# A change to a kernel

A Trainium2 kernel in Tile. Each change is traced through the code before it is run; then its result is given, and at the end why.

## The inputs

The reference program's inputs, by name, type and shape:

~~~text
x: float32 [4, 256, 256]
itok_BxS_13_99985: int32 [4, 256]
ctx_2048: float32 [4, 256, 256]
itok_BxS_0_1023: int32 [4, 256]
mask_BxSx4224_bf0: bool [4, 256, 528]
L0_ffn_gate_w: float32 [256, 768]
L0_ffn_up_w: float32 [256, 768]
L0_ffn_down_w: float32 [768, 256]
L0_ffn_gate_scale: float32 [768]
L0_ffn_up_scale: float32 [768]
L0_ffn_down_scale: float32 [256]
L1_ffn_w1: float32 [704, 256]
L1_ffn_w2: float32 [256, 704]
L1_ffn_w3: float32 [704, 256]
L2_xattn_wq: float32 [256, 256]
L2_xattn_wk: float32 [256, 256]
L2_xattn_wv: float32 [256, 256]
L2_xattn_wo: float32 [256, 256]
L2_ffn_gate_w: float32 [1024, 256]
L2_ffn_gate_b: float32 [1024]
L2_ffn_val_w: float32 [1024, 256]
L2_ffn_val_b: float32 [1024]
L2_ffn_out_w: float32 [256, 1024]
L2_ffn_out_b: float32 [256]
L3_xattn_W_kvc: float32 [256, 64]
L3_xattn_W_dq: float32 [256, 96]
L3_xattn_W_uq: float32 [96, 2048]
L3_xattn_W_qr: float32 [96, 1024]
L3_xattn_W_uk: float32 [64, 2048]
L3_xattn_W_kr: float32 [64, 64]
L3_xattn_W_uv: float32 [64, 2048]
L3_xattn_W_o: float32 [2048, 256]
L3_ffn_gate_w: float32 [256, 64]
L3_ffn_gate_proj_w: float32 [64, 256, 96]
L3_ffn_up_proj_w: float32 [64, 256, 96]
L3_ffn_down_proj_w: float32 [64, 96, 256]
~~~

## The kernel

This version passes the check below. Parts that the changes do not touch are left out, as marked.

~~~python
from contextlib import ExitStack
import numpy as np
import concourse.bacc as bacc
import concourse.bass as bass
import concourse.tile as tile
from concourse import mybir
from concourse._compat import with_exitstack
from concourse.bass_utils import run_bass_kernel_spmd
from concourse.masks import make_identity
F32 = mybir.dt.float32
BF16 = mybir.dt.bfloat16
I32 = mybir.dt.int32
AF = mybir.ActivationFunctionType
ALU = mybir.AluOpType
AX = mybir.AxisListType
P = 128
B, S, D = 4, 256, 256
NTOK = B * S
NT = NTOK // P
CH = 512
NCH = NTOK // CH
TPC = CH // P
LN_EPS = 1e-5
QEPS = 1e-5
ROUND = 1.5 * 2.0**23
# ... lines 26 to 30 left out
H3, HD3, R3, QC3, KVC3, LOOKBACK = 16, 128, 64, 96, 64, 8
NEG = 1e30
E3, I3, K3 = 64, 96, 8
GU_GROUP, DN_GROUP = 4, 8
CAP = 192
RPP = 2 * CAP // P
NROWS = E3 * CAP
NPAIR = NTOK * K3
HW = D + 2
def chunks_of(n):
    return [(i, min(P, n - i)) for i in range(0, n, P)]
@with_exitstack
def model(ctx: ExitStack, tc: tile.TileContext, a: dict, out: bass.AP):
    nc = tc.nc
    PSUM = bass.MemoryType.PSUM
    const = ctx.enter_context(tc.tile_pool(name="const", bufs=1))
    psum = ctx.enter_context(tc.tile_pool(name="psum", bufs=2, space=PSUM))
    small = ctx.enter_context(tc.tile_pool(name="small", bufs=6))
    before_experts = ExitStack()
    stage = before_experts.enter_context(tc.tile_pool(name="stage", bufs=8))
    acts = before_experts.enter_context(tc.tile_pool(name="acts", bufs=2))
    dram = ctx.enter_context(tc.tile_pool(name="dram", bufs=1, space=bass.MemoryType.DRAM))
    def ps_mm(shape, name):
        return psum.tile(shape, F32, tag="mm", name=name, bufs=4)
    def ps_tp(shape, name, dtype=F32):
        return psum.tile(shape, dtype, tag="tp", name=name, bufs=2)
    def ps_acc(shape, name):
        return psum.tile(shape, F32, tag="acc", name=name, bufs=2)
    def staged(parts, cols, name):
        t = stage.tile([P, K3 * HW], F32, tag="stg", name=name)
        return t[:parts, :cols]
    def act2(shape, name, dtype=F32):
        return acts.tile(shape, dtype, tag="act2", name=name, bufs=12)
    def act4(shape, name):
        return acts.tile(shape, F32, tag="act4", name=name, bufs=8)
    def scal(n, name):
        return small.tile([P, n], F32, tag=f"s{n}", name=name)
    xb = [const.tile([P, 2, D], F32, tag=f"x{b}", name=f"x{b}") for b in range(B)]
    def x_t(t):
        return xb[t // 2][:, t % 2, :]
    for b in range(B):
        nc.sync.dma_start(xb[b], a["x"][b].rearrange("(h p) d -> p h d", p=P))
    ctxT = const.tile([P, 2, NTOK], F32, tag="ctxT", name="ctxT")
    nc.scalar.dma_start(ctxT, a["ctxT"].rearrange("(c p) r -> p c r", p=P))
    ids = const.tile([P, 2 * NT], I32, tag="ids", name="ids")
    nc.sync.dma_start(ids, a["ids"])
    ident = const.tile([P, P], F32, tag="ident", name="ident")
    make_identity(nc, ident)
    identb = const.tile([P, P], BF16, tag="identb", name="identb")
    nc.vector.tensor_copy(identb, ident)
    ones = const.tile([P, P], F32, tag="ones", name="ones")
    nc.gpsimd.memset(ones, 1.0)
    mhalf = const.tile([P, 1], F32, tag="mhalf", name="mhalf")
# ... lines 84 to 96 left out
    sc0 = const.tile([P, 12], F32, tag="sc0", name="sc0")
    nc.sync.dma_start(sc0, a["w0_scales"])
    def row_bcast(name, n):
        t = const.tile([P, n], F32, tag=name, name=name)
        nc.sync.dma_start(t, a[name].partition_broadcast(P))
        return t
    dsc0 = row_bcast("w0_dscale", D)
    cx = const.tile([P, NT, D], F32, tag="cx", name="cx")
    nc.sync.dma_start(cx, a["ctx"].rearrange("b (h p) d -> p (b h) d", p=P))
    hs = dram.tile([NROWS, HW], F32, tag="hs", name="hs")
    yd = dram.tile([NPAIR, D], F32, tag="yd", name="yd")
    blank = const.tile([P, HW], F32, tag="blank", name="blank")
# ... lines 109 to 114 left out
    nc.sync.dma_start(
        hs[:, :].rearrange("(p j) d -> p j d", p=P),
        blank.unsqueeze(1).to_broadcast([P, NROWS // P, HW]),
    )
    def layernorm(t, pool=None):
        st = small.tile([P, 6], F32, tag="bst", name="bst")
        nc.vector.bn_stats(st, x_t(t))
        mv = scal(2, "mv")
        nc.vector.bn_aggr(mv, st)
        rstd = scal(1, "rstd")
        nc.gpsimd.tensor_scalar(rstd, mv[:, 1:2], LN_EPS, None, ALU.add)
        nc.gpsimd.tensor_tensor(rstd, rstd, mhalf, ALU.pow)
        h = (pool or acts).tile([P, D], F32, tag="h", name="h", bufs=2 if pool else 4)
        nc.vector.tensor_scalar(h, x_t(t), mv[:, 0:1], rstd, ALU.subtract, ALU.mult)
        return h
    def ln_transposed(c):
        hT = act4([P, 2, CH], "hT")
        for k in range(TPC):
            h = layernorm(c * TPC + k)
            tp = ps_tp([P, 2, P], "tp_h")
            for dc in range(2):
                nc.tensor.transpose(tp[:, dc, :], h[:, dc * P : (dc + 1) * P], ident)
            nc.scalar.copy(hT[:, :, k * P : (k + 1) * P], tp)
        return hT
    def add_to_x(t, y):
        nc.vector.tensor_add(x_t(t), y, x_t(t))
    def softmax_rows(e, s, rows, scale):
        nb = scal(rows, "nb")
        nc.vector.tensor_reduce(nb, s, AX.X, ALU.max, negate=True)
        if scale != 1.0:
            nc.gpsimd.tensor_scalar(nb, nb, scale, None, ALU.mult)
        tot = scal(rows, "tot")
        for r in range(rows):
            nc.scalar.activation(
                e[:, r, :], s[:, r, :], AF.Exp, bias=nb[:, r : r + 1], scale=scale,
                accum_out=tot[:, r : r + 1],
            )
        inv = scal(rows, "inv")
        nc.vector.reciprocal(inv, tot)
        for r in range(rows):
            nc.vector.tensor_scalar_mul(e[:, r, :], e[:, r, :], inv[:, r : r + 1])
    def fp8_round(w):
        m = act4(w.shape, "q8")
        nc.vector.tensor_scalar(
            m.bitcast(I32), w.bitcast(I32), 0x7F800000, None, ALU.bitwise_and
        )
        nc.vector.tensor_scalar(m, m, 2.0**-6, 1.5 * 2.0**20, ALU.max, ALU.mult)
        nc.vector.tensor_add(w, w, m)
        nc.vector.tensor_sub(w, w, m)
        nc.vector.tensor_scalar(m, w, 1.1 * 2.0**119, 0.0, ALU.mult, ALU.mult)
        nc.gpsimd.tensor_add(w, w, m)
    def ternary(parts, n_weights, name):
        ab = scal(len(parts), name + "_ab")
        nc.gpsimd.memset(ab, 0.0)
        for k, (w, _) in enumerate(parts):
            nc.vector.tensor_reduce(
                ab[: w.shape[0], k : k + 1], w, AX.X, ALU.add, apply_absolute_value=True
            )
        ps = ps_acc([P, len(parts)], "ps_ab")
        nc.tensor.matmul(ps, ones, ab, start=True, stop=True)
        mean = const.tile([P, 1], F32, tag=name + "_m", name=name + "_m")
        nc.vector.tensor_reduce(mean, ps, AX.X, ALU.add)
        nc.vector.tensor_scalar(mean, mean, 1.0 / n_weights, QEPS, ALU.mult, ALU.max)
        inv = scal(1, name + "_i")
        nc.vector.reciprocal(inv, mean)
        for w, q in parts:
            r = inv[: w.shape[0]]
            nc.vector.tensor_scalar(w, w, r, 1.0, ALU.mult, ALU.min)
            nc.vector.tensor_scalar(w, w, -1.0, ROUND, ALU.max, ALU.add)
            nc.vector.tensor_scalar(q, w, ROUND, None, ALU.subtract)
        return mean
    def quantise(src, n, c_w):
        am = scal(1, "am")
        nc.vector.tensor_reduce(am, src, AX.X, ALU.max, apply_absolute_value=True)
# ... lines 189 to 201 left out
        return q, back
    def transposed_bf16(q, n):
        cs = chunks_of(n)
        tp = ps_tp([P, len(cs), P], "tp_q", BF16)
        qT = act2([P, len(cs), P], "qT", BF16)
        for k, (o, w) in enumerate(cs):
            nc.tensor.transpose(tp[:w, k, :], q[:, o : o + w], identb)
        full = n // P
        nc.scalar.copy(qT[:, :full, :], tp[:, :full, :])
        if n % P:
            nc.scalar.copy(qT[: n % P, full, :], tp[: n % P, full, :])
        return qT
    idf = const.tile([P, 2 * NT], F32, tag="idf", name="idf")
    nc.vector.tensor_copy(idf, ids)
    emask = const.tile([P, E0, NT], F32, tag="emask", name="emask")
    for e in range(E0):
# ... lines 218 to 223 left out
        else:
            below = scal(NT, "below")
            nc.vector.tensor_scalar(below, idf[:, :NT], hi, None, ALU.is_lt)
            nc.vector.scalar_tensor_tensor(m, idf[:, :NT], lo, below, ALU.is_ge, ALU.mult)
    def ctx_rows(dc, b, o, n):
        return ctxT[:, dc, b * S + o : b * S + o + n]
    for c in range(NCH):
        hT = ln_transposed(c)
# ... lines 232 to 275 left out
    for c in range(NCH):
        hT = ln_transposed(c)
# ... lines 278 to 291 left out
        for k in range(TPC):
# ... lines 293 to 298 left out
            ys = acts.tile([P, D], F32, tag="ys", name="ys", bufs=2)
            nc.vector.tensor_mul(ys, y, dsc0)
            nc.gpsimd.tensor_add(x_t(c * TPC + k), ys, x_t(c * TPC + k))
    q1 = [const.tile([P, 2 * I1], BF16, tag=f"q1{k}", name=f"q1{k}") for k in range(2)]
    q12 = const.tile([P, 6 * D], BF16, tag="q12", name="q12")
# ... lines 304 to 375 left out
        for k, (_, w) in enumerate(cs):
# ... lines 377 to 381 left out
    q2 = [const.tile([P, 2 * I2], BF16, tag=f"q2{k}", name=f"q2{k}") for k in range(3)]
    mean2 = [ternary([(st2[k], q2[k])], I2 * D, f"t2{k}") for k in range(3)]
    w3 = {}
    for name, cols in (("w3_kvc", KVC3), ("w3_dq", QC3)):
        w3[name] = const.tile([P, 2, cols], F32, tag=name, name=name)
        nc.sync.dma_start(w3[name], a[name].rearrange("(c p) e -> p c e", p=P))
    for name in ("w3_kr", "w3_krot"):
        w3[name] = const.tile([KVC3, R3], F32, tag=name, name=name)
        nc.sync.dma_start(w3[name], a[name])
    rope = const.tile([P, 2, S], F32, tag="rope", name="rope")
    nc.sync.dma_start(rope[KVC3:, :, :], a["rope"])
    wq3 = staged(QC3, H3 * P, "wq3").rearrange("c (h k) -> c h k", h=H3)
    nc.sync.dma_start(wq3[:, :, KVC3:], a["w3_qr"].rearrange("c (h r) -> c h r", h=H3))
    wrot3 = const.tile([QC3, H3, R3], F32, tag="wrot3", name="wrot3")
    nc.sync.dma_start(wrot3, a["w3_qrot"].rearrange("c (h r) -> c h r", h=H3))
    uqT = staged(P, H3 * QC3, "w3_uqT").rearrange("p (h c) -> p h c", h=H3)
    nc.sync.dma_start(uqT, a["w3_uqT"])
    kv_st = staged(P, 2 * H3 * KVC3, "w3_ukvT")
# ... lines 400 to 410 left out
    gate3 = const.tile([P, 2, E3], F32, tag="gate3", name="gate3")
    nc.sync.dma_start(gate3, a["w3_gate"].rearrange("(c p) e -> p c e", p=P))
    for c in range(NCH):
        hT = ln_transposed(c)
# ... lines 415 to 436 left out
        for bb in range(CH // S):
# ... lines 438 to 473 left out
    for t in range(NT):
# ... lines 475 to 500 left out
        ys = acts.tile([P, D], F32, tag="ys", name="ys", bufs=2)
        nc.vector.scalar_tensor_tensor(ys, y, ko, b2o, ALU.mult, ALU.add)
        nc.gpsimd.tensor_add(x_t(t), ys, x_t(t))
    for g in range(2):
        ps = ps_mm([QC3, 8, KVC3], "ps_A")
# ... lines 506 to 509 left out
        nc.vector.tensor_copy(wq3[:, g * 8 : (g + 1) * 8, :KVC3], ps)
    bo3 = staged(P, H3 // 2 * D, "bo3").rearrange("p (h e) -> p h e", h=H3 // 2)
    for hp in range(H3 // 2):
        ps = ps_acc([P, D], "ps_B")
        for k in range(2):
# ... lines 515 to 518 left out
            )
        nc.scalar.copy(bo3[:, hp, :], ps)
    kcat = const.tile([P, NTOK], F32, tag="kcat", name="kcat")
    kvc = const.tile([P, NT, KVC3], F32, tag="kvc", name="kvc")
    lat, rot = slice(0, KVC3), slice(KVC3, P)
    def rotated(dst, raw, turned):
        parts = []
        for k, src in enumerate((raw, turned)):
            t = act2([P, CH // S, S], "rt")
            nc.vector.tensor_mul(
                t[rot],
                src[rot, :].rearrange("p (b s) -> p b s", s=S),
                rope[rot, k, :].unsqueeze(1).to_broadcast([R3, CH // S, S]),
            )
            parts.append(t)
        nc.gpsimd.tensor_add(dst.rearrange("p (b s) -> p b s", s=S), parts[0][rot], parts[1][rot])
    for c in range(NCH):
        cols = slice(c * CH, (c + 1) * CH)
        ps = ps_mm([P, CH], "ps_kv")
        for dc in range(2):
            nc.tensor.matmul(
                ps[lat, :], w3["w3_kvc"][:, dc, :], ctxT[:, dc, cols], start=dc == 0, stop=dc == 1
            )
        nc.scalar.copy(kcat[lat, cols], ps[lat, :])
        raw, turned = ps_mm([P, CH], "ps_kr"), ps_mm([P, CH], "ps_kt")
        nc.tensor.matmul(raw[rot, :], w3["w3_kr"], kcat[lat, cols], start=True, stop=True)
        nc.tensor.matmul(turned[rot, :], w3["w3_krot"], kcat[lat, cols], start=True, stop=True)
        rotated(kcat[rot, cols], raw, turned)
    for t in range(NT):
        ps = ps_acc([P, KVC3], "ps_kvc")
        for dc in range(2):
            nc.tensor.matmul(
                ps, ctxT[:, dc, t * P : (t + 1) * P], w3["w3_kvc"][:, dc, :],
                start=dc == 0, stop=dc == 1,
            )
        nc.vector.tensor_copy(kvc[:, t, :], ps)
    kpos_i = const.tile([P, S], I32, tag="kpos_i", name="kpos_i")
    nc.gpsimd.iota(kpos_i, pattern=[[1, S]], base=0, channel_multiplier=0)
    kpos = const.tile([P, S], F32, tag="kpos", name="kpos")
    nc.vector.tensor_copy(kpos, kpos_i)
    wmask = staged(P, NT * S, "wmask").rearrange("p (t k) -> p t k", t=NT)
    for t in range(NT):
        d = acts.tile([P, S], F32, tag="ys", name="d", bufs=2)
        nc.vector.tensor_scalar(d, kpos, idf[:, NT + t : NT + t + 1], None, ALU.subtract)
        m = wmask[:, t, :]
        nc.vector.tensor_scalar(m, d, 0.0, None, ALU.is_le)
        nc.vector.scalar_tensor_tensor(m, d, float(-LOOKBACK), m, ALU.is_ge, ALU.mult)
        nc.vector.tensor_scalar(m, m, 1.0, NEG, ALU.subtract, ALU.mult)
    for c in range(NCH):
        hT = ln_transposed(c)
        ps = ps_mm([QC3, CH], "ps_qc")
        for dc in range(2):
            nc.tensor.matmul(
                ps, w3["w3_dq"][:, dc, :], hT[:, dc, :], start=dc == 0, stop=dc == 1
            )
        qc = act2([QC3, CH], "qc")
        nc.scalar.copy(qc, ps)
        uT = [act4([P, 2, CH], "uT") for _ in range(H3 // 4)]
        for hd in range(H3):
            raw, turned = ps_mm([P, CH], "ps_q"), ps_mm([P, CH], "ps_qt")
            nc.tensor.matmul(raw, wq3[:, hd, :], qc, start=True, stop=True)
            nc.tensor.matmul(turned[rot, :], wrot3[:, hd, :], qc, start=True, stop=True)
            qcat = act2([P, CH], "qcat")
            nc.scalar.copy(qcat[lat, :], raw[lat, :])
            rotated(qcat[rot, :], raw, turned)
            ur = slice((hd % 2) * KVC3, (hd % 2 + 1) * KVC3)
            for bb in range(CH // S):
                b, o = c * (CH // S) + bb, bb * S
                s = ps_mm([P, 2, S], "ps_s3")
                for qt in range(2):
                    nc.tensor.matmul(
                        s[:, qt, :], qcat[:, o + qt * P : o + (qt + 1) * P],
                        kcat[:, b * S : (b + 1) * S], start=True, stop=True,
                    )
                e = act2([P, 2, S], "e3")
                nc.vector.scalar_tensor_tensor(
                    e, s, (HD3 + R3) ** -0.5, wmask[:, 2 * b : 2 * b + 2, :], ALU.mult, ALU.add
                )
                softmax_rows(e, e, 2, 1.0)
                tp = ps_tp([P, 2, S], "tp_e3")
                for kc in range(2):
                    for qt in range(2):
                        nc.tensor.transpose(
                            tp[:, kc, qt * P : (qt + 1) * P], e[:, qt, kc * P : (kc + 1) * P], ident
                        )
                eT = act2([P, 2, S], "eT3")
                nc.scalar.copy(eT, tp)
                pu = ps_acc([P, S], "ps_u3")
                for kc in range(2):
                    nc.tensor.matmul(
                        pu[ur, :], kvc[:, 2 * b + kc, :], eT[:, kc, :], start=kc == 0, stop=kc == 1
                    )
                nc.scalar.copy(uT[hd // 4][ur, hd // 2 % 2, o : o + S], pu[ur, :])
        for k in range(TPC):
            y = ps_acc([P, D], "ps_y")
            for hp in range(H3 // 2):
                nc.tensor.matmul(
                    y, uT[hp // 2][:, hp % 2, k * P : (k + 1) * P], bo3[:, hp, :],
                    start=hp == 0, stop=hp == H3 // 2 - 1,
                )
            add_to_x(c * TPC + k, y)
    tri = const.tile([P, P], BF16, tag="tri", name="tri")
# ... lines 621 to 623 left out
        channel_multiplier=-1,
    )
    onesb = const.tile([P, P], BF16, tag="onesb", name="onesb")
    nc.gpsimd.memset(onesb, 1.0)
    first_i = const.tile([P, E3], I32, tag="first_i", name="first_i")
    nc.gpsimd.iota(first_i, pattern=[[-CAP, E3]], base=NROWS, channel_multiplier=0)
    first = const.tile([P, E3], F32, tag="first", name="first")
    nc.vector.tensor_copy(first, first_i)
    sel = const.tile([P, NT, E3], BF16, tag="sel", name="sel")
    rwo = const.tile([P, NT, E3], F32, tag="rwo", name="rwo")
    slots = const.tile([P, NT, K3], I32, tag="slots", name="slots")
    over = const.tile([P, NT], F32, tag="over", name="over")
    puts = []
    for c in range(NCH):
        hT = act4([P, 2, CH], "hT")
        for k in range(TPC):
            t = c * TPC + k
            h = layernorm(t)
            tp = ps_tp([P, 2, P], "tp_h")
            for dc in range(2):
                nc.tensor.transpose(tp[:, dc, :], h[:, dc * P : (dc + 1) * P], ident)
            nc.scalar.copy(hT[:, :, k * P : (k + 1) * P], tp)
            ps = ps_acc([P, E3], "ps_l")
            for dc in range(2):
                nc.tensor.matmul(
                    ps, hT[:, dc, k * P : (k + 1) * P], gate3[:, dc, :],
                    start=dc == 0, stop=dc == 1,
                )
            lg = acts.tile([P, E3], F32, tag="lg", name="lg", bufs=2)
            nc.vector.tensor_copy(lg, ps)
            top = scal(K3, "top")
            nc.vector.max(top, lg)
            rest = acts.tile([P, E3], F32, tag="rest", name="rest", bufs=2)
            nc.vector.match_replace(rest, top, lg, -3.0e38)
            nc.vector.tensor_tensor(sel[:, t, :], rest, lg, ALU.not_equal)
            pos = ps_acc([P, E3], "ps_pos")
            for u in range(t + 1):
                nc.tensor.matmul(
                    pos, onesb if u < t else tri, sel[:, u, :], start=u == 0, stop=u == t
                )
            ok = acts.tile([P, E3], F32, tag="ok", name="ok", bufs=2)
            nc.vector.scalar_tensor_tensor(ok, pos, float(CAP), sel[:, t, :], ALU.is_lt, ALU.mult)
            v = acts.tile([P, E3], F32, tag="v", name="v", bufs=2)
            nc.vector.tensor_sub(v, first, pos)
            nc.vector.tensor_mul(v, v, ok)
            v8 = scal(K3, "v8")
# ... lines 670 to 673 left out
            nb = scal(1, "nb1")
            nc.vector.tensor_scalar(nb, top[:, 0:1], -1.0, None, ALU.mult)
            nc.scalar.activation(lg, lg, AF.Exp, bias=nb)
            nc.vector.tensor_mul(lg, lg, sel[:, t, :])
            tot = scal(1, "tot1")
            nc.vector.tensor_reduce(tot, lg, AX.X, ALU.add)
            nc.vector.reciprocal(tot, tot)
            nc.vector.tensor_scalar_mul(lg, lg, tot)
            nc.vector.tensor_mul(ok, lg, ok)
            nc.vector.tensor_sub(rwo[:, t, :], lg, ok)
            nc.vector.tensor_reduce(over[:, t : t + 1], rwo[:, t, :], AX.X, ALU.max)
            eq = act2([P, K3, E3], "eq")
# ... lines 686 to 688 left out
            )
            nc.vector.tensor_mul(eq, eq, ok.unsqueeze(1).to_broadcast([P, K3, E3]))
            hx = staged(P, K3 * HW, "hx").rearrange("p (j d) -> p j d", j=K3)
            nc.gpsimd.iota(
                hx[:, :, D : D + 1].bitcast(I32), pattern=[[1, K3], [0, 1]], base=t * P * K3,
                channel_multiplier=K3,
            )
            nc.scalar.copy(hx[:, :, :D], h.unsqueeze(1).to_broadcast([P, K3, D]))
            nc.vector.tensor_reduce(hx[:, :, D + 1], eq, AX.X, ALU.add)
            for j in range(K3):
                put = nc.gpsimd.indirect_dma_start(
                    out=hs[:, :],
                    out_offset=bass.IndirectOffsetOnAxis(ap=slots[:, t, j : j + 1], axis=0),
                    in_=hx[:, j, :], in_offset=None, bounds_check=NROWS - 1, oob_is_err=False,
                )
                tc.declare_no_dep(put.ins, group="put", reason="distinct rows")
                tc.add_to_no_dep_group("put", put.ins)
                puts.append(put.ins)
    before_experts.close()
    moe = ctx.enter_context(tc.tile_pool(name="moe", bufs=2, reuse_waits="tile"))
    def moe_tile(shape, tag, bufs):
        return moe.tile(shape, F32, tag=tag, name=tag, bufs=bufs)
    backs = []
    for p in range(E3 // 2):
# ... lines 713 to 719 left out
        rows = slice(e * CAP, (e + 2) * CAP)
        hb = moe_tile([P, RPP, HW], "hb", 4)
        ld = nc.sync.dma_start(
            hb.rearrange("p j d -> p (j d)"), hs[rows, :].rearrange("(p j) d -> p (j d)", p=P)
        )
        for put in puts:
            tc.add_manual_dep(
                ld.ins, put.name,
                mybir.DependencyInfo(mybir.DependencyClass.Sync, mybir.DependencyReason.DATA),
                reason="the table is whole",
            )
        hbT = moe_tile([P, 2, RPP, P], "hbT", 2)
        for dc in range(2):
# ... lines 733 to 736 left out
        pg, pu = ps_mm([I3, 2, RPP, P // 2], "ps_g3"), ps_mm([I3, 2, RPP, P // 2], "ps_u3")
        for k, ps in enumerate((pg, pu)):
# ... lines 739 to 775 left out
    ps = ps_acc([P, NT], "ps_over")
    nc.tensor.matmul(ps, ones, over, start=True, stop=True)
    left = scal(1, "left")
    nc.vector.tensor_reduce(left, ps, AX.X, ALU.add)
    left_i = small.tile([P, 1], I32, tag="left_i", name="left_i", bufs=1)
    nc.vector.tensor_scalar(left_i, left, 0.0, None, ALU.is_gt)
    rv = nc.values_load(left_i[0:1, 0:1], min_val=0, max_val=1)
    with tc.If(rv > 0):
        hTs = [moe_tile([P, 2, CH], "hT_left", 2) for _ in range(NCH)]
        for t in range(NT):
            h = layernorm(t, moe)
            tp = ps_tp([P, 2, P], "tp_h")
            for dc in range(2):
                nc.tensor.transpose(tp[:, dc, :], h[:, dc * P : (dc + 1) * P], ident)
# ... lines 790 to 813 left out
    for t in range(NT):
        gat = moe_tile([P, K3, D], "gat", 3)
        ld = nc.sync.dma_start(
            gat, yd[t * P * K3 : (t + 1) * P * K3, :].rearrange("(p j) d -> p j d", p=P)
        )
        for back in backs:
            tc.add_manual_dep(
# ... lines 821 to 832 left out
    finish(nc, xb, out)
def finish(nc, xb, out):
    for b in range(B):
        nc.sync.dma_start(out[b].rearrange("(h p) d -> p h d", p=P), xb[b])
def rope_tables():
    half = R3 // 2
    inv = (1.0 / np.float32(10000.0) ** (np.arange(half, dtype=np.float32) / np.float32(half)))
    ang = np.arange(S, dtype=np.float32)[None, :] * inv.astype(np.float32)[:, None]
    cos, sin = np.cos(ang), np.sin(ang)
    return np.stack(
        [np.concatenate([cos, cos]), np.concatenate([-sin, sin])], axis=1
    ).astype(np.float32)
def halves_swapped(w, n):
    r, c = w.shape
    return w.reshape(r, c // n, 2, n // 2)[:, :, ::-1].reshape(r, c)
def by_head_transposed(w, n_heads):
    return w.reshape(w.shape[0], n_heads, -1).transpose(2, 1, 0)
def laid_out(i):
    by_tile = lambda v: v.reshape(NT, P).T
    cols = lambda v: v.reshape(-1, P).T
    gu = np.stack([i["L3_ffn_gate_proj_w"], i["L3_ffn_up_proj_w"]])
    arrays = {
# ... lines 855 to 878 left out
        "w3_kr": i["L3_xattn_W_kr"],
        "w3_krot": halves_swapped(i["L3_xattn_W_kr"], R3),
        "w3_qr": i["L3_xattn_W_qr"],
        "w3_qrot": halves_swapped(i["L3_xattn_W_qr"], R3),
        "w3_uqT": by_head_transposed(i["L3_xattn_W_uq"], H3),
        "w3_ukT": by_head_transposed(i["L3_xattn_W_uk"], H3),
        "w3_uvT": by_head_transposed(i["L3_xattn_W_uv"], H3),
# ... lines 886 to 892 left out
def kernel(**inputs):
# ... lines 894 to 896 left out
    for name, v in arrays.items():
        in_map[f"in_{name}"] = v
        aps[name] = nc.dram_tensor(
            f"in_{name}", v.shape, mybir.dt.from_np(v.dtype), kind="ExternalInput"
        ).ap()
    out = nc.dram_tensor("out", (B, S, D), F32, kind="ExternalOutput").ap()
# ... lines 903 to 907 left out
~~~

## The check

Each version is built for the chip and then run in the instruction-level simulator with its race detector on. The run must end, and the outputs must be finite and agree with the reference within bounds. A version can fail by a data race, a semaphore race, a deadlock, NaN or inf, wrong values, a read of memory that it has not written, or a refusal by the build. The simulator fills memory that was never written with NaN and refuses most reads of bytes that still belong to an earlier tile. Tile gives a tile its slot at its first write; tiles of one tag take their slots in the order in which the code first writes them, while other ready work may be reordered; a deadlock over slots is found when the kernel is built.

## Change 1, to the kernel above

~~~diff
--- before.py
+++ after.py
@@ -1,4 +1,5 @@
 from contextlib import ExitStack
+from functools import partial
 import numpy as np
 import concourse.bacc as bacc
 import concourse.bass as bass
@@ -31,6 +32,7 @@
 H3, HD3, R3, QC3, KVC3, LOOKBACK = 16, 128, 64, 96, 64, 8
 NEG = 1e30
 E3, I3, K3 = 64, 96, 8
+ORDERED = {mybir.EngineType.PE, mybir.EngineType.DVE, mybir.EngineType.Activation}
 GU_GROUP, DN_GROUP = 4, 8
 CAP = 192
 RPP = 2 * CAP // P
@@ -48,7 +50,8 @@
     small = ctx.enter_context(tc.tile_pool(name="small", bufs=6))
     before_experts = ExitStack()
     stage = before_experts.enter_context(tc.tile_pool(name="stage", bufs=8))
-    acts = before_experts.enter_context(tc.tile_pool(name="acts", bufs=2))
+    before_attention = before_experts.enter_context(ExitStack())
+    acts = before_attention.enter_context(tc.tile_pool(name="acts", bufs=2))
     dram = ctx.enter_context(tc.tile_pool(name="dram", bufs=1, space=bass.MemoryType.DRAM))
     def ps_mm(shape, name):
         return psum.tile(shape, F32, tag="mm", name=name, bufs=4)
@@ -382,18 +385,24 @@
     q2 = [const.tile([P, 2 * I2], BF16, tag=f"q2{k}", name=f"q2{k}") for k in range(3)]
     mean2 = [ternary([(st2[k], q2[k])], I2 * D, f"t2{k}") for k in range(3)]
     w3 = {}
-    for name, cols in (("w3_kvc", KVC3), ("w3_dq", QC3)):
-        w3[name] = const.tile([P, 2, cols], F32, tag=name, name=name)
-        nc.sync.dma_start(w3[name], a[name].rearrange("(c p) e -> p c e", p=P))
+    w3["w3_dq"] = const.tile([P, 2, QC3], F32, tag="w3_dq", name="w3_dq")
+    nc.sync.dma_start(w3["w3_dq"], a["w3_dq"].rearrange("(c p) e -> p c e", p=P))
+    w3["w3_kvc"] = const.tile([P, 2, 2, KVC3], F32, tag="w3_kvc", name="w3_kvc")
+    for i in range(2):
+        nc.sync.dma_start(
+            w3["w3_kvc"][:, :, i, :], a["w3_kvc"].rearrange("(c p) e -> p c e", p=P)
+        )
     for name in ("w3_kr", "w3_krot"):
-        w3[name] = const.tile([KVC3, R3], F32, tag=name, name=name)
-        nc.sync.dma_start(w3[name], a[name])
+        w3[name] = const.tile([KVC3, 2, R3], F32, tag=name, name=name)
+        for i in range(2):
+            nc.sync.dma_start(w3[name][:, i, :], a[name])
     rope = const.tile([P, 2, S], F32, tag="rope", name="rope")
-    nc.sync.dma_start(rope[KVC3:, :, :], a["rope"])
-    wq3 = staged(QC3, H3 * P, "wq3").rearrange("c (h k) -> c h k", h=H3)
-    nc.sync.dma_start(wq3[:, :, KVC3:], a["w3_qr"].rearrange("c (h r) -> c h r", h=H3))
-    wrot3 = const.tile([QC3, H3, R3], F32, tag="wrot3", name="wrot3")
-    nc.sync.dma_start(wrot3, a["w3_qrot"].rearrange("c (h r) -> c h r", h=H3))
+    for i in range(2):
+        nc.sync.dma_start(rope[i * R3 : (i + 1) * R3, :, :], a["rope"])
+    wq3 = staged(QC3, 2 * H3 * R3, "wq3").rearrange("c (k h) -> c k h", k=2)
+    nc.sync.dma_start(wq3[:, 1, :], a["w3_qr"])
+    wrot3 = const.tile([QC3, H3 * R3], F32, tag="wrot3", name="wrot3")
+    nc.sync.dma_start(wrot3, a["w3_qrot"])
     uqT = staged(P, H3 * QC3, "w3_uqT").rearrange("p (h c) -> p h c", h=H3)
     nc.sync.dma_start(uqT, a["w3_uqT"])
     kv_st = staged(P, 2 * H3 * KVC3, "w3_ukvT")
@@ -507,7 +516,7 @@
             nc.tensor.matmul(
                 ps[:, k, :], uqT[:, g * 8 + k, :], ukT[:, g * 8 + k, :], start=True, stop=True
             )
-        nc.vector.tensor_copy(wq3[:, g * 8 : (g + 1) * 8, :KVC3], ps)
+        nc.vector.tensor_copy(wq3[:, 0, g * CH : (g + 1) * CH], ps)
     bo3 = staged(P, H3 // 2 * D, "bo3").rearrange("p (h e) -> p h e", h=H3 // 2)
     for hp in range(H3 // 2):
         ps = ps_acc([P, D], "ps_B")
@@ -518,105 +527,68 @@
                 start=True, stop=True,
             )
         nc.scalar.copy(bo3[:, hp, :], ps)
-    kcat = const.tile([P, NTOK], F32, tag="kcat", name="kcat")
-    kvc = const.tile([P, NT, KVC3], F32, tag="kvc", name="kvc")
-    lat, rot = slice(0, KVC3), slice(KVC3, P)
-    def rotated(dst, raw, turned):
-        parts = []
-        for k, src in enumerate((raw, turned)):
-            t = act2([P, CH // S, S], "rt")
-            nc.vector.tensor_mul(
-                t[rot],
-                src[rot, :].rearrange("p (b s) -> p b s", s=S),
-                rope[rot, k, :].unsqueeze(1).to_broadcast([R3, CH // S, S]),
-            )
-            parts.append(t)
-        nc.gpsimd.tensor_add(dst.rearrange("p (b s) -> p b s", s=S), parts[0][rot], parts[1][rot])
+    keys3 = staged(P, 2 * NTOK, "keys3").rearrange("p (i s) -> p i s", i=2)
+    kvc = const.tile([P, NT, KVC3 + 1], F32, tag="kvc", name="kvc")
+    lower, upper = slice(0, KVC3), slice(KVC3, P)
+    def latent(dst, ps):
+        nc.scalar.copy(dst[lower, 0], ps[lower])
+        nc.scalar.copy(dst[upper, 1], ps[upper])
+    def turn(ps, k, pool, tag, bufs):
+        t = pool.tile([P, 2, S], F32, tag=tag, name="rt", bufs=bufs)
+        nc.vector.tensor_mul(t, ps, rope[:, k, :].unsqueeze(1).to_broadcast([P, 2, S]))
+        return t
+    def rotated(dst, parts):
+        nc.gpsimd.tensor_add(dst[lower, 1], parts[0][lower], parts[1][lower])
+        nc.gpsimd.tensor_add(dst[upper, 0], parts[0][upper], parts[1][upper])
     for c in range(NCH):
         cols = slice(c * CH, (c + 1) * CH)
         ps = ps_mm([P, CH], "ps_kv")
         for dc in range(2):
             nc.tensor.matmul(
-                ps[lat, :], w3["w3_kvc"][:, dc, :], ctxT[:, dc, cols], start=dc == 0, stop=dc == 1
-            )
-        nc.scalar.copy(kcat[lat, cols], ps[lat, :])
-        raw, turned = ps_mm([P, CH], "ps_kr"), ps_mm([P, CH], "ps_kt")
-        nc.tensor.matmul(raw[rot, :], w3["w3_kr"], kcat[lat, cols], start=True, stop=True)
-        nc.tensor.matmul(turned[rot, :], w3["w3_krot"], kcat[lat, cols], start=True, stop=True)
-        rotated(kcat[rot, cols], raw, turned)
+                ps, w3["w3_kvc"][:, dc].rearrange("p i e -> p (i e)"), ctxT[:, dc, cols],
+                start=dc == 0, stop=dc == 1,
+            )
+        latent(keys3[:, :, cols], ps)
+        raw, turned = ps_mm([P, 2, S], "ps_kr"), ps_mm([P, 2, S], "ps_kt")
+        for ps, w in ((raw, w3["w3_kr"]), (turned, w3["w3_krot"])):
+            nc.tensor.matmul(
+                ps, w.rearrange("p i e -> p (i e)"), keys3[lower, 0, cols], start=True, stop=True
+            )
+        rotated(
+            keys3[:, :, cols].rearrange("p i (b s) -> p i b s", b=2),
+            [turn(ps, k, acts, "act2", 12) for k, ps in enumerate((raw, turned))],
+        )
     for t in range(NT):
         ps = ps_acc([P, KVC3], "ps_kvc")
         for dc in range(2):
             nc.tensor.matmul(
-                ps, ctxT[:, dc, t * P : (t + 1) * P], w3["w3_kvc"][:, dc, :],
+                ps, ctxT[:, dc, t * P : (t + 1) * P], w3["w3_kvc"][:, dc, 0, :],
                 start=dc == 0, stop=dc == 1,
             )
-        nc.vector.tensor_copy(kvc[:, t, :], ps)
+        nc.vector.tensor_copy(kvc[:, t, :KVC3], ps)
+    nc.gpsimd.memset(kvc[:, :, KVC3 :], 1.0)
     kpos_i = const.tile([P, S], I32, tag="kpos_i", name="kpos_i")
     nc.gpsimd.iota(kpos_i, pattern=[[1, S]], base=0, channel_multiplier=0)
     kpos = const.tile([P, S], F32, tag="kpos", name="kpos")
     nc.vector.tensor_copy(kpos, kpos_i)
-    wmask = staged(P, NT * S, "wmask").rearrange("p (t k) -> p t k", t=NT)
+    seg = idf[:, NT:]
+    wmask = const.tile([P, NT, S], BF16, tag="wmask", name="wmask")
     for t in range(NT):
         d = acts.tile([P, S], F32, tag="ys", name="d", bufs=2)
-        nc.vector.tensor_scalar(d, kpos, idf[:, NT + t : NT + t + 1], None, ALU.subtract)
-        m = wmask[:, t, :]
+        nc.vector.tensor_scalar(d, kpos, seg[:, t : t + 1], None, ALU.subtract)
+        m = act2([P, S], "m3")
         nc.vector.tensor_scalar(m, d, 0.0, None, ALU.is_le)
         nc.vector.scalar_tensor_tensor(m, d, float(-LOOKBACK), m, ALU.is_ge, ALU.mult)
-        nc.vector.tensor_scalar(m, m, 1.0, NEG, ALU.subtract, ALU.mult)
-    for c in range(NCH):
-        hT = ln_transposed(c)
-        ps = ps_mm([QC3, CH], "ps_qc")
-        for dc in range(2):
-            nc.tensor.matmul(
-                ps, w3["w3_dq"][:, dc, :], hT[:, dc, :], start=dc == 0, stop=dc == 1
-            )
-        qc = act2([QC3, CH], "qc")
-        nc.scalar.copy(qc, ps)
-        uT = [act4([P, 2, CH], "uT") for _ in range(H3 // 4)]
-        for hd in range(H3):
-            raw, turned = ps_mm([P, CH], "ps_q"), ps_mm([P, CH], "ps_qt")
-            nc.tensor.matmul(raw, wq3[:, hd, :], qc, start=True, stop=True)
-            nc.tensor.matmul(turned[rot, :], wrot3[:, hd, :], qc, start=True, stop=True)
-            qcat = act2([P, CH], "qcat")
-            nc.scalar.copy(qcat[lat, :], raw[lat, :])
-            rotated(qcat[rot, :], raw, turned)
-            ur = slice((hd % 2) * KVC3, (hd % 2 + 1) * KVC3)
-            for bb in range(CH // S):
-                b, o = c * (CH // S) + bb, bb * S
-                s = ps_mm([P, 2, S], "ps_s3")
-                for qt in range(2):
-                    nc.tensor.matmul(
-                        s[:, qt, :], qcat[:, o + qt * P : o + (qt + 1) * P],
-                        kcat[:, b * S : (b + 1) * S], start=True, stop=True,
-                    )
-                e = act2([P, 2, S], "e3")
-                nc.vector.scalar_tensor_tensor(
-                    e, s, (HD3 + R3) ** -0.5, wmask[:, 2 * b : 2 * b + 2, :], ALU.mult, ALU.add
-                )
-                softmax_rows(e, e, 2, 1.0)
-                tp = ps_tp([P, 2, S], "tp_e3")
-                for kc in range(2):
-                    for qt in range(2):
-                        nc.tensor.transpose(
-                            tp[:, kc, qt * P : (qt + 1) * P], e[:, qt, kc * P : (kc + 1) * P], ident
-                        )
-                eT = act2([P, 2, S], "eT3")
-                nc.scalar.copy(eT, tp)
-                pu = ps_acc([P, S], "ps_u3")
-                for kc in range(2):
-                    nc.tensor.matmul(
-                        pu[ur, :], kvc[:, 2 * b + kc, :], eT[:, kc, :], start=kc == 0, stop=kc == 1
-                    )
-                nc.scalar.copy(uT[hd // 4][ur, hd // 2 % 2, o : o + S], pu[ur, :])
-        for k in range(TPC):
-            y = ps_acc([P, D], "ps_y")
-            for hp in range(H3 // 2):
-                nc.tensor.matmul(
-                    y, uT[hp // 2][:, hp % 2, k * P : (k + 1) * P], bo3[:, hp, :],
-                    start=hp == 0, stop=hp == H3 // 2 - 1,
-                )
-            add_to_x(c * TPC + k, y)
+        nc.vector.tensor_scalar(wmask[:, t, :], m, 1.0, NEG, ALU.subtract, ALU.mult)
+    far, below = scal(NT, "far"), scal(NT, "below0")
+    nc.vector.tensor_scalar(below, seg, 0.0, None, ALU.is_lt)
+    nc.vector.scalar_tensor_tensor(far, seg, float(P - 1), below, ALU.is_gt, ALU.add)
+    ps = ps_acc([P, NT], "ps_far")
+    nc.tensor.matmul(ps, ones, far, start=True, stop=True)
+    n_far = scal(1, "n_far")
+    nc.vector.tensor_reduce(n_far, ps, AX.X, ALU.add)
+    far_i = small.tile([P, 1], I32, tag="far_i", name="far_i", bufs=1)
+    nc.vector.tensor_scalar(far_i, n_far, 0.0, None, ALU.is_gt)
     tri = const.tile([P, P], BF16, tag="tri", name="tri")
     nc.gpsimd.memset(tri, 1.0)
     nc.gpsimd.affine_select(
@@ -633,37 +605,176 @@
     rwo = const.tile([P, NT, E3], F32, tag="rwo", name="rwo")
     slots = const.tile([P, NT, K3], I32, tag="slots", name="slots")
     over = const.tile([P, NT], F32, tag="over", name="over")
-    puts = []
-    for c in range(NCH):
-        hT = act4([P, 2, CH], "hT")
-        for k in range(TPC):
-            t = c * TPC + k
-            h = layernorm(t)
-            tp = ps_tp([P, 2, P], "tp_h")
-            for dc in range(2):
-                nc.tensor.transpose(tp[:, dc, :], h[:, dc * P : (dc + 1) * P], ident)
-            nc.scalar.copy(hT[:, :, k * P : (k + 1) * P], tp)
-            ps = ps_acc([P, E3], "ps_l")
+    before_attention.close()
+    att = before_experts.enter_context(tc.tile_pool(name="att", bufs=2))
+    def att_tile(shape, tag, bufs=2):
+        return att.tile(shape, F32, tag=tag, name=tag, bufs=bufs)
+    class Queries:
+        def __init__(self, b):
+            self.b = b
+        def norm(self):
+            self.q = [
+                staged(P, H3 // 2 * S, f"q{i}").rearrange("p (h s) -> p h s", h=H3 // 2)
+                for i in range(2)
+            ]
+            self.h = [layernorm(2 * self.b + k, att) for k in range(2)]
+        def transpose(self):
+            self.hT = att_tile([P, 2, S], "hT")
+            for k, h in enumerate(self.h):
+                nc.scalar.copy(self.hT[:, :, k * P : (k + 1) * P], transposed(h))
+        def down(self):
+            ps = ps_mm([QC3, S], "ps_qc")
             for dc in range(2):
                 nc.tensor.matmul(
-                    ps, hT[:, dc, k * P : (k + 1) * P], gate3[:, dc, :],
-                    start=dc == 0, stop=dc == 1,
-                )
-            lg = acts.tile([P, E3], F32, tag="lg", name="lg", bufs=2)
-            nc.vector.tensor_copy(lg, ps)
+                    ps, w3["w3_dq"][:, dc, :], self.hT[:, dc, :], start=dc == 0, stop=dc == 1
+                )
+            self.qc = att_tile([QC3, S], "qc")
+            nc.scalar.copy(self.qc, ps)
+        def product(self, w, g, name):
+            ps = ps_mm([P, 2, S], name)
+            for k in range(2):
+                hp = 2 * g + k
+                nc.tensor.matmul(
+                    ps[:, k, :], w[:, hp * P : (hp + 1) * P], self.qc, start=True, stop=True
+                )
+            return ps
+        def first(self, g):
+            self.lat, self.raw = self.product(wq3[:, 0], g, "ps_ql"), self.product(wq3[:, 1], g, "ps_qr")
+        def first_out(self, g):
+            for i, r in enumerate((lower, upper)):
+                nc.scalar.copy(self.q[i][r, 2 * g : 2 * g + 2, :], self.lat[r])
+            self.parts = [turn(self.raw, 0, att, "rt", 4)]
+        def second(self, g):
+            self.turned = self.product(wrot3, g, "ps_qt")
+        def second_out(self, g):
+            self.parts.append(turn(self.turned, 1, att, "rt", 4))
+            for i, r in ((1, lower), (0, upper)):
+                nc.gpsimd.tensor_add(
+                    self.q[i][r, 2 * g : 2 * g + 2, :], self.parts[0][r], self.parts[1][r]
+                )
+    def transposed(h):
+        tp = ps_tp([P, 2, P], "tp_h")
+        for dc in range(2):
+            nc.tensor.transpose(tp[:, dc, :], h[:, dc * P : (dc + 1) * P], ident)
+        return tp
+    class Unit:
+        def __init__(self, nk, t, first, n, tail):
+            self.nk, self.t, self.first, self.n, self.tail = nk, t, first, n, tail
+        def scores(self, queries):
+            q = slice(self.t % 2 * P, (self.t % 2 + 1) * P)
+            b, n = self.t // 2, self.nk * P
+            self.s = ps_mm([P, self.n, n], "ps_s3")
+            nc.tensor.matmul(
+                self.s, identb, wmask[:, self.t, :n].unsqueeze(1).to_broadcast([P, self.n, n]),
+                start=True, stop=False,
+            )
+            for k in range(self.n):
+                hd = self.first + k
+                nc.tensor.matmul(
+                    self.s[:, k, :], queries.q[hd % 2][:, hd // 2, q],
+                    keys3[:, hd % 2, b * S : b * S + n], start=False, stop=k == self.n - 1,
+                )
+        def shift(self):
+            shape = [P, self.n, self.nk * P]
+            nm = scal(self.n, "nm")
+            nc.vector.tensor_reduce(nm, self.s, AX.X, ALU.max, negate=True)
+            self.e = att_tile(shape, "e3", 4)
+            nc.vector.tensor_tensor(self.e, self.s, nm.unsqueeze(2).to_broadcast(shape), ALU.add)
+        def exp(self):
+            nc.scalar.activation(self.e, self.e, AF.Exp, scale=(HD3 + R3) ** -0.5)
+        def transpose(self):
+            self.tp = ps_tp([P, self.n, self.nk, P], "tp_e3")
+            for k in range(self.n):
+                for kc in range(self.nk):
+                    nc.tensor.transpose(
+                        self.tp[:, k, kc, :], self.e[:, k, kc * P : (kc + 1) * P], ident
+                    )
+        def evict(self):
+            self.eT = att_tile([P, self.n, self.nk, P], "eT3", 3)
+            nc.scalar.copy(self.eT, self.tp)
+        def values(self):
+            self.u = ps_acc([P, self.n, KVC3 + 1], "ps_u3")
+            for k in range(self.n):
+                for kc in range(self.nk):
+                    nc.tensor.matmul(
+                        self.u[:, k, :], self.eT[:, k, kc, :], kvc[:, self.t // 2 * 2 + kc, :],
+                        start=kc == 0, stop=kc == self.nk - 1,
+                    )
+        def divide(self):
+            if self.first == 0:
+                self.tail.ut = att_tile([P, H3, KVC3], "ut")
+            inv = scal(self.n, "inv3")
+            nc.vector.reciprocal(inv, self.u[:, :, KVC3])
+            nc.vector.tensor_tensor(
+                self.tail.ut[:, self.first : self.first + self.n, :], self.u[:, :, :KVC3],
+                inv.unsqueeze(2).to_broadcast([P, self.n, KVC3]), ALU.mult,
+            )
+    class Tail:
+        def __init__(self, t):
+            self.t = t
+        def transpose(self):
+            self.tp = []
+            for g in range(2):
+                tp = ps_mm([P, 4, P], "tp_u3")
+                for k in range(4):
+                    hp = 4 * g + k
+                    nc.tensor.transpose(
+                        tp[:, k, :],
+                        self.ut[:, 2 * hp : 2 * hp + 2, :].rearrange("p h e -> p (h e)"), ident,
+                    )
+                self.tp.append(tp)
+        def evict(self):
+            self.uT = att_tile([P, H3 // 2, P], "uT")
+            for g, tp in enumerate(self.tp):
+                nc.scalar.copy(self.uT[:, 4 * g : 4 * g + 4, :], tp)
+        def out(self):
+            self.y = ps_mm([P, D], "ps_y")
+            for hp in range(H3 // 2):
+                nc.tensor.matmul(
+                    self.y, self.uT[:, hp, :], bo3[:, hp, :], start=hp == 0, stop=hp == H3 // 2 - 1
+                )
+        def add(self):
+            add_to_x(self.t, self.y)
+            self.h = layernorm(self.t, att)
+        def rows(self):
+            self.hx = att_tile([P, K3, HW], "hx", 1)
+            nc.gpsimd.iota(
+                self.hx[:, :, D : D + 1].bitcast(I32), pattern=[[1, K3], [0, 1]],
+                base=self.t * P * K3, channel_multiplier=K3,
+            )
+            nc.scalar.copy(self.hx[:, :, :D], self.h.unsqueeze(1).to_broadcast([P, K3, D]))
+        def turn(self):
+            self.hT = att_tile([P, 2, P], "hTr")
+            nc.scalar.copy(self.hT, transposed(self.h))
+        def logits(self):
+            self.l = ps_mm([P, E3], "ps_l")
+            for dc in range(2):
+                nc.tensor.matmul(
+                    self.l, self.hT[:, dc, :], gate3[:, dc, :], start=dc == 0, stop=dc == 1
+                )
+        def choose(self):
+            lg = self.lg = att_tile([P, E3], "lg")
+            nc.vector.tensor_copy(lg, self.l)
             top = scal(K3, "top")
             nc.vector.max(top, lg)
-            rest = acts.tile([P, E3], F32, tag="rest", name="rest", bufs=2)
+            rest = att_tile([P, E3], "rest")
             nc.vector.match_replace(rest, top, lg, -3.0e38)
-            nc.vector.tensor_tensor(sel[:, t, :], rest, lg, ALU.not_equal)
-            pos = ps_acc([P, E3], "ps_pos")
-            for u in range(t + 1):
+            nc.vector.tensor_tensor(sel[:, self.t, :], rest, lg, ALU.not_equal)
+            nb = scal(1, "nb1")
+            nc.vector.tensor_scalar(nb, top[:, 0:1], -1.0, None, ALU.mult)
+            nc.scalar.activation(lg, lg, AF.Exp, bias=nb)
+        def count(self):
+            self.pos = ps_mm([P, E3], "ps_pos")
+            for u in range(self.t + 1):
                 nc.tensor.matmul(
-                    pos, onesb if u < t else tri, sel[:, u, :], start=u == 0, stop=u == t
-                )
-            ok = acts.tile([P, E3], F32, tag="ok", name="ok", bufs=2)
+                    self.pos, onesb if u < self.t else tri, sel[:, u, :],
+                    start=u == 0, stop=u == self.t,
+                )
+        def put(self):
+            t, lg, pos = self.t, self.lg, self.pos
+            ok = att_tile([P, E3], "ok")
             nc.vector.scalar_tensor_tensor(ok, pos, float(CAP), sel[:, t, :], ALU.is_lt, ALU.mult)
-            v = acts.tile([P, E3], F32, tag="v", name="v", bufs=2)
+            v = att_tile([P, E3], "v")
             nc.vector.tensor_sub(v, first, pos)
             nc.vector.tensor_mul(v, v, ok)
             v8 = scal(K3, "v8")
@@ -671,39 +782,90 @@
             nc.vector.tensor_scalar(
                 slots[:, t, :], v8, -1.0, float(NROWS), ALU.mult, ALU.add
             )
-            nb = scal(1, "nb1")
-            nc.vector.tensor_scalar(nb, top[:, 0:1], -1.0, None, ALU.mult)
-            nc.scalar.activation(lg, lg, AF.Exp, bias=nb)
             nc.vector.tensor_mul(lg, lg, sel[:, t, :])
             tot = scal(1, "tot1")
             nc.vector.tensor_reduce(tot, lg, AX.X, ALU.add)
             nc.vector.reciprocal(tot, tot)
             nc.vector.tensor_scalar_mul(lg, lg, tot)
             nc.vector.tensor_mul(ok, lg, ok)
-            nc.vector.tensor_sub(rwo[:, t, :], lg, ok)
-            nc.vector.tensor_reduce(over[:, t : t + 1], rwo[:, t, :], AX.X, ALU.max)
-            eq = act2([P, K3, E3], "eq")
+            eq = att_tile([P, K3, E3], "eq")
             nc.vector.tensor_tensor(
                 eq, v.unsqueeze(1).to_broadcast([P, K3, E3]),
                 v8.unsqueeze(2).to_broadcast([P, K3, E3]), ALU.is_equal,
             )
             nc.vector.tensor_mul(eq, eq, ok.unsqueeze(1).to_broadcast([P, K3, E3]))
-            hx = staged(P, K3 * HW, "hx").rearrange("p (j d) -> p j d", j=K3)
-            nc.gpsimd.iota(
-                hx[:, :, D : D + 1].bitcast(I32), pattern=[[1, K3], [0, 1]], base=t * P * K3,
-                channel_multiplier=K3,
-            )
-            nc.scalar.copy(hx[:, :, :D], h.unsqueeze(1).to_broadcast([P, K3, D]))
-            nc.vector.tensor_reduce(hx[:, :, D + 1], eq, AX.X, ALU.add)
+            nc.vector.tensor_reduce(self.hx[:, :, D + 1], eq, AX.X, ALU.add)
+            nc.vector.tensor_sub(rwo[:, t, :], lg, ok)
+            nc.vector.tensor_reduce(over[:, t : t + 1], rwo[:, t, :], AX.X, ALU.max)
             for j in range(K3):
                 put = nc.gpsimd.indirect_dma_start(
                     out=hs[:, :],
                     out_offset=bass.IndirectOffsetOnAxis(ap=slots[:, t, j : j + 1], axis=0),
-                    in_=hx[:, j, :], in_offset=None, bounds_check=NROWS - 1, oob_is_err=False,
+                    in_=self.hx[:, j, :], in_offset=None, bounds_check=NROWS - 1, oob_is_err=False,
                 )
                 tc.declare_no_dep(put.ins, group="put", reason="distinct rows")
                 tc.add_to_no_dep_group("put", put.ins)
-                puts.append(put.ins)
+    def attend(nk, queries):
+        n = 4 // nk
+        upt = H3 // n
+        todo = {}
+        def at(step, slot, f, *args):
+            todo.setdefault((step, slot), []).append(partial(f, *args))
+        for t in range(NT):
+            if t % 2 == 0:
+                b = t // 2
+                if b:
+                    queries = Queries(b)
+                    z = 2 * (b - 1) * upt
+                    at(z - 3, 50, queries.norm)
+                    at(z - 2, 50, queries.transpose)
+                    at(z - 1, 50, queries.down)
+                    for g in range(4):
+                        s = z + g // 2 * upt + g % 2 * upt // 4
+                        at(s, 46, queries.first, g)
+                        at(s, 56, queries.first_out, g)
+                        at(s, 65, queries.second, g)
+                        at(s + 1, 9, queries.second_out, g)
+            tail = Tail(t)
+            for g in range(upt):
+                u = Unit(nk, t, g * n, n, tail)
+                s = t * upt + g
+                at(s - 1, 30, u.scores, queries)
+                at(s, 20, u.shift)
+                at(s, 25, u.exp)
+                at(s + 1, 10, u.transpose)
+                at(s + 1, 15, u.evict)
+                at(s + 1, 40, u.values)
+                at(s + 2, 5, u.divide)
+            s = (t + 1) * upt
+            at(s + 2, 50, tail.transpose)
+            at(s + 2, 55, tail.evict)
+            at(s + 3, 50, tail.out)
+            at(s + 4, 8, tail.add)
+            at(s + 5, 35, tail.turn)
+            at(s + 5, 60, tail.rows)
+            at(s + 6, 35, tail.logits)
+            at(s + 6, 50, tail.choose)
+            at(s + 7, 35, tail.count)
+            at(s + 7, 50, tail.put)
+        with tc.manual_schedule(engines=ORDERED):
+            for key in sorted(todo):
+                for f in todo[key]:
+                    f()
+    queries = Queries(0)
+    queries.norm()
+    queries.transpose()
+    queries.down()
+    for g in range(4):
+        queries.first(g)
+        queries.first_out(g)
+        queries.second(g)
+        queries.second_out(g)
+    rv = nc.values_load(far_i[0:1, 0:1], min_val=0, max_val=1)
+    with tc.If(rv == 0) as cmp:
+        attend(1, queries)
+    with cmp.Else():
+        attend(2, queries)
     before_experts.close()
     moe = ctx.enter_context(tc.tile_pool(name="moe", bufs=2, reuse_waits="tile"))
     def moe_tile(shape, tag, bufs):
@@ -719,15 +881,9 @@
             nc.sync.dma_start(gu, a["w3_gu"][:, e : e + GU_GROUP, :, :])
         rows = slice(e * CAP, (e + 2) * CAP)
         hb = moe_tile([P, RPP, HW], "hb", 4)
-        ld = nc.sync.dma_start(
+        nc.sync.dma_start(
             hb.rearrange("p j d -> p (j d)"), hs[rows, :].rearrange("(p j) d -> p (j d)", p=P)
         )
-        for put in puts:
-            tc.add_manual_dep(
-                ld.ins, put.name,
-                mybir.DependencyInfo(mybir.DependencyClass.Sync, mybir.DependencyReason.DATA),
-                reason="the table is whole",
-            )
         hbT = moe_tile([P, 2, RPP, P], "hbT", 2)
         for dc in range(2):
             tp = ps_tp([P, RPP, P], "tp_hb")
@@ -878,8 +1034,8 @@
         "w3_dq": i["L3_xattn_W_dq"],
         "w3_kr": i["L3_xattn_W_kr"],
         "w3_krot": halves_swapped(i["L3_xattn_W_kr"], R3),
-        "w3_qr": i["L3_xattn_W_qr"],
-        "w3_qrot": halves_swapped(i["L3_xattn_W_qr"], R3),
+        "w3_qr": halves_swapped(i["L3_xattn_W_qr"], 2 * R3),
+        "w3_qrot": halves_swapped(halves_swapped(i["L3_xattn_W_qr"], R3), 2 * R3),
         "w3_uqT": by_head_transposed(i["L3_xattn_W_uq"], H3),
         "w3_ukT": by_head_transposed(i["L3_xattn_W_uk"], H3),
         "w3_uvT": by_head_transposed(i["L3_xattn_W_uv"], H3),
~~~

### Trace

1. Hunks, in order.
- Imports `partial`; `ORDERED` names PE, DVE and Activation, not GpSimd.
- `acts` moves into a nested stack that closes before attention.
- `w3_kvc`, `w3_kr`, `w3_krot` and `rope` are loaded twice; `wq3` becomes [96, 2, 1024]; `wrot3` [96, 1024].
- The `ps_A` copy goes to `wq3[:, 0, g*512:(g+1)*512]`.
- `keys3` (tag "stg") replaces `kcat`; `kvc` gains a ones column; `wmask` becomes const BF16; `far_i` is new.
- New pool `att`; classes `Queries`, `Unit`, `Tail`; `attend` under `tc.If`/`Else` with `manual_schedule`.
- `puts` and the manual dependencies of the `hb` loads are removed.
- Host: heads of `w3_qr` and `w3_qrot` are swapped within pairs.

2. Do the layouts agree? `latent` writes `keys3[lower,0]` and `keys3[upper,1]`; `rotated` writes `[lower,1]` and `[upper,0]`. So key 0 is latent over rope, key 1 rope over latent. In `product`, columns `hp*128` of `wq3[:,0]` hold head 2hp then 2hp+1. `first_out` puts lower into `q[0]` lower (even latent) and upper into `q[1]` upper (odd latent). `halves_swapped(.., 2*R3)` puts the odd head's rope first, so `((1, lower), (0, upper))` completes both. `scores` pairs `q[hd % 2]` with `keys3[:, hd % 2]`; all four quarters are written.

3. Is the score accumulation sound? `s` is [128, 4, 128] or [128, 2, 256], 512 fp32, one bank. The mask matmul has `start=True` over the whole bank; later matmuls have `start=False` and add where the bits are set, as the Trainium skill, "PSUM — Partial Sum Buffer", states. In `values`, u is 4×65 = 260 columns; each k group finishes before the next `start`, which clears bits and keeps data. The scale moved into `Exp` after the max subtraction, giving the same softmax; the ones column gives the sum. With nk=1, `far` = 0 means every seg is in 0..127, so keys from 128 on were masked anyway.

4. Tag "mm", 4 slots, nk=1: upt=4, `scores` of unit s at (s−1,30), last read by `shift` at (s,20). Tail t has s = 4(t+1). Queries b has z = 8(b−1), g at z+0, z+1, z+4, z+5 (`g % 2 * upt // 4` = 1). `second_out` at (s+1,9) frees `turned`.
- Step 6: at 30 nothing was live: `turned` of step 5 was freed at 9, the scores written in step 5 at 20. Scores plus two `tp_u3` at 50: 3, the pair freed at 55.
- Step 7: scores, `ps_qc` (z−1=7), `ps_y` of tail 0: 3.
- Step 8: `add` at 8 frees `ps_y`; scores, lat, raw: 3; then scores and turned.
- Step 10: scores, `ps_l` (35, read by `choose` at 50), tail 1 `tp_u3` pair at 50. Tail 0 was registered first, so `choose` precedes; at worst 4.
- Step 11: scores, `ps_pos`, `ps_y`: 3. Step 15: scores, pos, `ps_qc`, y: 4.
For nk=1 the count never passes 4. For nk=2 (upt=8) g sits at z+0, 2, 8, 10 and tails every 8 steps; at step 10 scores, lat, raw and the `tp_u3` pair make 5 in written order, but `turn` on DVE can free raw without waiting for `evict`.

5. Tags "tp" and "acc", 2 slots each. Unit `transpose` at 10 is evicted at 15; `transposed(h)` is copied in the same call. `u` is written at (s+1,40) and read at (s+2,5), before the next `values`. One live at a time.

6. Tag "h" in `att`, bufs 2. Tail t writes h at (4t+8, 8) and last reads at (4t+9, 60): steps 8–9, 12–13, 16–17. `norm` at z−3 = −3, 5, 13, slot 50; both h read at (z−2, 50). At (5,50) no tail h exists yet. At (13,50) tail 1's h (written at 12,8) is still live, so the second h of Queries 3 needs that slot. It is freed by `turn` (13,35) and `rows` (13,60). The second layernorm's DVE write stands at 50 in DVE order and waits for the ACT copy in `rows` at 60. Is there a cycle?

7. What does that ACT copy wait for? On ACT before it in step 13: `evict`, `exp`, `turn`, then `first_out` only if a query group sits here. Queries 2 has z=8, so g at 8, 9, 12, 13: g=3 is at step 13. `first_out` (13,56) puts two ACT copies of `self.lat`, which depend on PE `first` (13,46) and the q slot, none on DVE after slot 50. Its `turn` is DVE, behind the blocked h write, but ACT does not wait for it. Order check at slot 50 versus 46: `first` precedes. The copy in `rows` needs the `hx` slot, bufs 1, held by tail 0 until `put` at (11,50) and its DMAs, all earlier. The GpSimd `iota` is the first write of hx. GpSimd is outside `ORDERED`; the `rstd` ops need only `bn_aggr`, already issued. ACT reaches `rows`, frees h, DVE goes on. PE between: `first` needs mm slots: scores(13,30), lat, raw, with `turned` freed at 9. No cycle.

8. nk=2: `norm` at −3, 13, 29; tail h live over 12–13, 20–21, 28–29. Steps 13 and 29 show the same pattern, with no query group in them (g at z+0, 2, 8, 10), closed by the same ACT copy.

9. Tag "stg", 8 slots. Live: `wq3`, `bo3`, `keys3`, two q per batch. q of batch b is first written at z and read until step 8b+6; at step 8 batches 1 and 2 plus batch 0? Batch 0's last `scores` is at step 6, so 3+4 = 7 live; q of batch 0 stays allocated across both branches, so it may count until the branch ends: 3+2+4 = 9 at step 8? Batch 1 is written from step 0 and read through step 14; batch 2 is written from step 8. With batch 0 held, that is 9 slots against 8, if its release waits for the `Else` readers.

10. Follow that. Queries(0)'s tiles are written before `tc.If` and read in both branches; a tile is released after all its accessors, and the branch is scheduled as a unit, so the pair cannot return inside the first branch. Then the second q tile of batch 2 has no slot until batch 1 is freed after (14,30). `first_out` (8,56) on ACT would block, while PE `scores` through step 14 need mm slots freed via DVE and `exp` on ACT behind it. That is a cycle over slots, found at build. How the builder releases outer tiles inside a branch is not printed.

11. Removed waits: `hb` loads lose their manual edges to the puts, which are marked `declare_no_dep` only among themselves. The puts now sit inside the conditional block, which does not interleave with later code. Whether its end waits for DMA completion the Trainium skill does not say; the skill's "DMA: Bandwidth & Descriptors" warns that only the completion semaphore orders them. A race on `hs` is possible.

12. Ranking: the "stg" count of 9 against 8 would stop the build first, and follows from tiles live across both branches; the `hs` race comes later and is only possible. Forecast: deadlock over slots.

Verdict before the run: it deadlocks (chance of passing: 40 in 100).

### Result

The version deadlocked.

~~~text
DeadlockException: Deadlock detected!
Tile hx_4531 (needed by I-4532, InstIota from kernel.py::741) is waiting for a slot of tag 'hx' (without tag= or offset=, a tile's tag is its name) of pool 'att' (bufs=1); all of that tag's slots are held by hx_4273.
Tile q1_4060 (needed by I-4222, InstTensorCopy from kernel.py::645) is waiting for a slot of tag 'stg' of pool 'stage' (bufs=8); all of that tag's slots are held by bo3_3526, keys3_3559, q0_3704, q0_3823, q0_4059, q1_3705, q1_3824, wq3_2371.
If the tiles on a line above must be live at the same time, raise bufs= for their tag or give some of them another tag.
  line 1059, in kernel: with tile.TileContext(nc) as tc:
~~~

## Trying a fix

Steps 9 and 10 found this fault: batch 0's `q0_3704` and `q1_3705` stay held across both branches, beside `wq3`, `bo3`, `keys3`, batch 1's pair and `q0_4059`. That is 8, so `q1_4060` is the ninth. The `hx` line follows from it. Batch 0's queries must live inside each branch.

~~~diff
--- before.py
+++ after.py
@@ -806,5 +806,5 @@
                 tc.declare_no_dep(put.ins, group="put", reason="distinct rows")
                 tc.add_to_no_dep_group("put", put.ins)
-    def attend(nk, queries):
+    def attend(nk):
         n = 4 // nk
         upt = H3 // n
@@ -812,4 +812,10 @@
         def at(step, slot, f, *args):
             todo.setdefault((step, slot), []).append(partial(f, *args))
+        queries = Queries(0)
+        for f in (queries.norm, queries.transpose, queries.down):
+            at(-4, 0, f)
+        for g in range(4):
+            for f in (queries.first, queries.first_out, queries.second, queries.second_out):
+                at(-4, 0, f, g)
         for t in range(NT):
             if t % 2 == 0:
@@ -853,18 +859,9 @@
                 for f in todo[key]:
                     f()
-    queries = Queries(0)
-    queries.norm()
-    queries.transpose()
-    queries.down()
-    for g in range(4):
-        queries.first(g)
-        queries.first_out(g)
-        queries.second(g)
-        queries.second_out(g)
     rv = nc.values_load(far_i[0:1, 0:1], min_val=0, max_val=1)
     with tc.If(rv == 0) as cmp:
-        attend(1, queries)
+        attend(1)
     with cmp.Else():
-        attend(2, queries)
+        attend(2)
     before_experts.close()
     moe = ctx.enter_context(tc.tile_pool(name="moe", bufs=2, reuse_waits="tile"))
~~~

Each branch now owns its batch 0 pair, whose last `scores` comes before batch 2's first write, so tag "stg" holds at most 3 + 4 = 7 of 8 slots and no space is added. Key (-4, 0) sorts before the earliest other key, -3, and its steps drain in order. The `hx` wait should go with the stall. The risks left are the tight "h" and "mm" counts and the removed waits between the puts and the `hb` loads. Chance of passing: 70 in 100.

The patched version passed the check.

The build now finds no deadlock in either branch and the check passes; the patched version was not run on a chip. The patch cures the fault. "Batch 0's queries must live inside each branch" is too strong: the message also offers more `bufs=`, for which the space is not shown. It gives up overlap of batch 0's query work with code before `tc.If`, and both branches now hold that work. No second place needs mending.

## Why change 1 failed

Tile schedules everything inside an `If` or `Else` as one unit, and a slot returns only after the last of its tile's readers. A tile written before the pair and read in both branches thus adds to the tag's peak throughout the first. Before the change no `tc.If` stood around attention: each `qcat` came from tag "act2" and was written and last read within one turn of the `hd` loop.

On a chip. The build stops while the instructions are being ordered, so no program exists and nothing reaches a chip.

The trace in hindsight. Steps 9 and 10 decided it, and they hold. Step 10 rested on a guess about when outer tiles are released inside a branch; the message bears it out for the first branch. The `hx` wait was not foreseen; it went with the stall.

Steps 6 to 8 closed tag "h" at two slots in `att`. The patched version keeps that count and builds with both branches, so the build bears them out. Step 11's possible race on `hs` did not show: the patched version restores none of the manual dependencies and passed the simulator, which settles nothing about the chip.

To carry over. When a change writes pool tiles before `tc.If`/`Else` and the `Else` branch or later code reads them, count those tiles as held for the whole first branch and add them to the tag's peak inside it before comparing with `bufs`.
